# A change to a kernel

A Trainium2 kernel in raw Bass. Each change is traced through the code before it is run; then its result is given, and at the end why.

## The inputs

The reference program's inputs, by name, type and shape:

~~~text
x: float32 [8, 56, 512]
ctx_4096: float32 [8, 1500, 512]
mask_BxSxS2_ff0: float32 [8, 56, 1500]
g_xattn: float32 [1]
g_ffn: float32 [1]
L0_xattn_wq: float32 [512, 4096]
L0_xattn_wk: float32 [512, 1024]
L0_xattn_wv: float32 [512, 1024]
L0_xattn_wo: float32 [4096, 512]
L0_ffn_A: float32 [4, 16, 512]
L0_ffn_B: float32 [4, 512, 16]
L0_ffn_Wr: float32 [4, 512]
~~~

## The kernel

This version passes the check below. Parts that the changes do not touch are left out, as marked.

~~~python
from contextlib import ExitStack
import numpy as np
import concourse.bass as bass
from concourse import mybir
from concourse.alu_op_type import AluOpType as ALU
ACT = mybir.ActivationFunctionType
F32 = mybir.dt.float32
F32R = mybir.dt.float32r
AX_X = mybir.AxisListType.X
P = 128
B, SQ, D = 8, 56, 512
SK = 1500
HKV, REP, DH = 8, 4, 128
DC = D // P
HALF = DH // 2
TOK = B * SQ
ROWS = 2 * SQ
NTT = TOK // ROWS
HALVES = REP // 2
GQ = REP * SQ
GW = REP * DH
ST = 125
NT = SK // ST
SC = 500
NC = SK // SC
CT = SC // ST
PAIR = 2 * DH
VT = NT // 2
PT = NT // 2
STAGE_TILES = NT // 2
HEAD_TILES = REP * TOK // D
STAGE_RING = STAGE_TILES + HEAD_TILES
BANK = 512
RING = 2
PT_SLOTS = 3
EXPERTS, RANK = 4, 16
ER = EXPERTS * RANK
# ... lines 38 to 40 left out
PASSES = ((0, 0), (1, 0), (0, 1))
V_AHEAD = 4
V_REST = VT - V_AHEAD
SCORES = HALVES * NC
K_ITEMS = HKV * NC
SV_ITEMS = HKV * SCORES + (HKV // 2) * VT
T_ITEMS = HKV * PT + NT
PE_STEP = {
    "even": ("K00 S0 S1 K01 K02 S2 S3 K03 K10 S4 S5 K11 K12 K13 V40 K20 T0 T1 K21 V41 K22 T2 K23 PV0 V50 T3 PV1 T4 "
             "V51 PV2 T5 PV3 PV4 PV5"),
    "odd": ("S0 S1 K00 K01 S2 S3 K02 K03 S4 S5 K10 K11 K12 K13 K20 K21 T0 K22 T1 K23 T2 PV0 V00 T3 V01 PV1 PV2 V10 "
# ... lines 52 to 58 stand in the diff
ACT_STEP = {
    "even": "exp0 swap0 exp1 swap1 Q K0 T0 T1 V4 T2 swap2 T3 T4 V5 T5 K1 K2 out",
# ... lines 61 to 67 stand in the diff
    "even": ("mask0 mask1 mask2 mask3 max0 mask4 mask5 max1 cos0 sin0 rot0 cos1 T0 T1 sin1 rot1 norm T2 Q V4 inv cos2 T3 "
             "sin2 T4 rot2 V5 T5 out"),
    "odd": ("mask0 mask1 mask2 max0 mask3 mask4 mask5 max1 norm cos0 sin0 inv T0 rot0 T1 T2 cos1 V0 sin1 rot1 T3 T4 Q V1 "
# ... lines 71 to 81 stand in the diff
        digits = word[len(what):]
        numbers = tuple(int(x) for x in digits) if what in ("K", "V") else (int(digits),) if digits else (0,)
        yield what, numbers
def t_fills(table, kind):
    return [(what, n) for what, (n, *_) in tasks(table[kind]) if what in ("C", "T")]
# ... lines 87 to 92 stand in the diff
def k_item(b, g, c=0):
    return b * K_ITEMS + g * NC + c
def sv_item(b, g, i=0):
    return b * SV_ITEMS + (V_AHEAD + (g // 2) * (2 * SCORES + VT) + (g % 2) * (SCORES + V_REST) + i)
def v_fill(g, m):
    return m - (0 if g % 2 else V_AHEAD)
def t_item(b, g, j, last):
    return b * T_ITEMS + (NT + g * PT + t_place(step_kind(g, last), "T", j))
def c_item(b, m):
    return b * T_ITEMS + (NT + (HKV - 1) * PT + t_place("turn", "C", m))
def wait_apart(eng, sem, value, passed):
    eng.wait_ge(sem, value)
    eng.sem_inc(passed, 1)
class Shared:
    def __init__(self, nc, ctx):
        def sb(name, shape, dt=F32):
            return ctx.enter_context(nc.sbuf_tensor(name, shape, dt))
        def sem(name):
            return ctx.enter_context(nc.semaphore(name))
        self.ident = sb("ident", [P, P])
        self.w = [[sb(f"{n}_{h}", [P, DC, HKV * DH], F32R) for h in ("hi", "lo")] for n in ("wk", "wv")]
        self.stage = sb("stage", [P, STAGE_TILES, D])
        self.w_stage = [self.stage[:, n * (STAGE_TILES // 2):n * (STAGE_TILES // 2) + 2, :].rearrange("p t d -> p (t d)") for n in range(2)]
        self.tables = sb("k_tables", [P, 2, SK])
        self.mask_t = sb("mask_t", [ROWS, SK])
# ... lines 118 to 129 stand in the diff
        self.wo_loaded = [sem(f"wo_loaded{i}") for i in range(2)]
        self.attn_hi, self.attn_lo, self.wo_hi, self.wo_lo = (
            sem(n) for n in ("attn_hi_ready", "attn_lo_ready", "wo_hi_ready", "wo_lo_ready"))
    def output_operands(self, context_halves):
        heads = dict(u=2, h=REP)
        self.attn_s = [half[:, :, :].rearrange("p c s -> p (c s)")[:, 0:2 * REP * TOK].rearrange(
            "p (u h b s) -> p u h b s", b=B, **heads) for half in context_halves]
        self.wo_s = [half[:, :, :].rearrange("p c n -> p (c n)").rearrange("p (u h n) -> p u h n", **heads)
# ... lines 138 to 145 stand in the diff
    slot = m % STAGE_RING
    sp.dma_start(shared.c_slots[slot], ctx_v[bass.ds(b, 1), m].rearrange("b p d -> p (b d)")).then_inc(shared.stage_loaded[slot], 16)
def load_mask(sp, shared, mask, b):
    for r in range(2):
        sp.dma_start(shared.mask_t[r * SQ:(r + 1) * SQ, :],
                     mask[bass.ds(b, 1)].rearrange("b s n -> (b s) n")).then_inc(shared.mask_loaded, 16)
# ... lines 152 to 157 stand in the diff
def query_part(nc, ctx, shared, x, wq, wk, wv, ctx_in, mask, q_cos, q_sin, k_cos, k_sin, q_dram):
    ident, w = shared.ident, shared.w
    w_hi, w_lo, q_stored = shared.w_hi, shared.w_lo, shared.q_stored
    def sb(name, shape, dt=F32):
        return ctx.enter_context(nc.sbuf_tensor(name, shape, dt))
    def sem(name):
        return ctx.enter_context(nc.semaphore(name))
# ... lines 165 to 171 left out
    xT = [sb(f"xT_{n}", [P, DC, TOK], F32R) for n in ("hi", "lo")]
    wq_raw = sb("wq_raw", [P, 2, DC, GW])
    wq_s = [sb(f"wq_{n}", [P, 2, DC, GW], F32R) for n in ("hi", "lo")]
    cos_t = sb("q_cos_t", [P, SQ])
# ... lines 176 to 182 stand in the diff
    wq_loaded = [sem(f"wq_loaded{i}") for i in range(2)]
    wq_first = [sem(f"wq_first{h}") for h in range(REP)]
# ... lines 185 to 191 left out
        sem(n) for n in ("q_ready", "q_free", "q_swapped", "q_sined", "q_cosined", "q_rotated"))
# ... lines 193 to 195 left out
    pairs = HKV // 2
    heads2 = 2 * REP
    block = ctx.enter_context(nc.Block())
    @block.sync
    def _(sp):
# ... lines 201 to 205 left out
        for t in range(NTT):
            sp.dma_start(x_tok[:, t, :], x_v[:, t]).then_inc(x_loaded[t], 16)
        for h in range(REP):
# ... lines 209 to 215 left out
        def two_groups(i, last):
            for u in range(2):
                if not last:
                    sp.wait_ge(wq_hi, i * 2 + (u + 1))
                    wait_apart(sp, wq_lo, i * 2 + (u + 1), sp_passed)
                    src = wq_v[:, :, bass.ds(i * (2 * GW) + (2 + u) * GW, GW)]
                    sp.dma_start(wq_raw[:, u], src).then_inc(wq_loaded[u], 16)
                sp.wait_ge(w_lo, i * 2 + (u + 1))
                if not last:
                    sp.dma_start(shared.w_stage[u],
                                 w_v[u][bass.ds(i + 1, 1)].rearrange("c p n -> p (c n)")).then_inc(shared.w_loaded[u], 16)
                else:
                    for m in range(u * (STAGE_TILES // 2), (u + 1) * (STAGE_TILES // 2)):
                        load_context(nc, sp, shared, context_views(ctx_in), 0, m)
        sp.wait_ge(first_lo, REP)
        with sp.Fori(0, pairs - 1) as i:
            two_groups(i, False)
        for n, table in enumerate((k_cos, k_sin)):
            sp.dma_start(shared.tables[:, n], table).then_inc(shared.tables_loaded, 16)
        load_mask(sp, shared, mask, 0)
        two_groups(pairs - 1, True)
        sp.wait_ge(q_stored[0], 16 * (pairs + 1))
    @block.gpsimd
    def _(pool):
# ... lines 240 to 246 left out
        def two_groups(i, last):
            for u in range(2):
                if not (last and u == 1):
                    wq_low(i * 2 + (u + 1), 1 - u)
                pool.wait_ge(w_hi, i * 2 + (u + 1))
                nc.gpsimd.tensor_tensor(w[u][1][:, bass.ds(i, 1), :], shared.w_stage[u][:, None, :],
                                        f32(w[u][0][:, bass.ds(i, 1), :]), ALU.subtract).then_inc(w_lo, 1)
# ... lines 254 to 262 left out
    def _(act):
# ... lines 264 to 268 left out
        for c in range(DC):
# ... lines 270 to 273 left out
            nc.scalar.activation(xT[0][:, c, :], xT_banks[:, c, 0:TOK], ACT.Copy).then_inc(xT_hi, 1)
        def two_groups(i, first, last):
            for u in range(2):
                if not (last and u == 1):
                    split_wq(i * 2 + (u + 1), 1 - u)
                act.wait_ge(shared.w_loaded[u], i * 16 + 16)
                nc.scalar.activation(w[u][0][:, bass.ds(i, 1), :], shared.w_stage[u][:, None, :],
                                     ACT.Copy).then_inc(w_hi, 1)
                for hh in range(REP):
                    act.wait_ge(q_ready, i * heads2 + (u * REP + hh + 1))
                    act.wait_ge(q_sined, i * heads2 + (u * REP + hh + 1))
                    for lo in range(2):
                        nc.scalar.activation(xT_banks[lo * HALF:(lo + 1) * HALF, hh, 0:TOK],
                                             q_banks[(1 - lo) * HALF:(2 - lo) * HALF, hh, 0:TOK], ACT.Copy).then_inc(q_swapped, 1)
                    if hh == 1 and not (first and u == 0):
                        store_group(i * 2 + (u - 1), 1 - u)
        def store_group(n, u):
            act.wait_ge(q_rotated, (n + 1) * REP)
# ... lines 292 to 299 left out
    def _(pe):
        pe.wait_ge(ident_ready, 1)
        for c in range(DC):
            for t in range(NTT):
                if c == 0:
                    pe.wait_ge(xn_ready, t + 1)
                mm = nc.tensor.transpose(xT_banks[:, c, t * ROWS:(t + 1) * ROWS], xn[:, t, c * P:(c + 1) * P],
                                         ident[0:ROWS, 0:ROWS])
            mm.then_inc(xT_banked, 1)
        def two_groups(i):
            for u in range(2):
                pe.wait_ge(wq_lo, i * 2 + (u + 1))
                for hh in range(REP):
                    pe.wait_ge(q_free, i * heads2 + (u * REP + hh + 1))
                    if u == 0:
                        pe.wait_ge(first_lo, hh + 1)
                    for c in range(DC):
                        if u == 0 and hh == 0:
                            pe.wait_ge(xT_lo, c + 1)
                        for n, (a, m) in enumerate(PASSES):
                            mm = nc.tensor.matmul(q_banks[:, hh, 0:TOK], wq_s[a][:, u, c, hh * DH:(hh + 1) * DH],
                                                  xT[m][:, c, :], start=(c == 0 and n == 0),
                                                  stop=(c == DC - 1 and n == len(PASSES) - 1))
                    mm.then_inc(q_ready, 1)
        with pe.Fori(0, pairs) as i:
            two_groups(i)
    @block.vector
    def _(dve):
        dve.sem_inc(q_free, REP)
        dve.sem_inc(q_sined, REP)
        for t in range(NTT):
            dve.wait_ge(x_loaded[t], 16)
# ... lines 332 to 343 left out
        for c in range(DC):
            dve.wait_ge(xT_hi, c + 1)
            nc.vector.tensor_tensor(xT[1][:, c, :], xT_banks[:, c, 0:TOK], f32(xT[0][:, c, :]),
                                    ALU.subtract).then_inc(xT_lo, 1)
        dve.wait_ge(tables_loaded, 32)
        cos_b = cos_t[:, None, :].broadcast_to([P, B, SQ])
        sin_b = sin_t[:, None, :].broadcast_to([P, B, SQ])
        def two_groups(i):
            for u in range(2):
                dve.wait_ge(q_stored[u], i * 16 + 16)
                for hh in range(REP):
                    n = u * REP + hh
                    s = hh % 2
                    bank = q_banks[:, hh, 0:TOK].rearrange("p (b s) -> p b s", b=B)
                    dve.wait_ge(q_swapped, i * (2 * heads2) + 2 * (n + 1))
                    nc.vector.tensor_tensor(q_sine[:, s], xT_banks[:, hh, 0:TOK].rearrange("p (b s) -> p b s", b=B),
                                            sin_b, ALU.mult).then_inc(q_sined, 1)
                    nc.vector.tensor_tensor(bank, bank, cos_b, ALU.mult).then_inc(q_cosined, 1)
                    dve.wait_ge(q_sined, i * heads2 + (REP + n + 1))
                    dve.wait_ge(q_cosined, i * heads2 + (n + 1))
                    nc.vector.tensor_tensor(q_rot[u][:, :, hh, :], bank, q_sine[:, s], ALU.add).then_inc(q_rotated, 1)
                    dve.wait_ge(q_rotated, i * heads2 + (n + 1))
                    dve.sem_inc(q_free, 1)
        with dve.Fori(0, pairs) as i:
            two_groups(i)
def attention_part(nc, ctx, shared, cT, ctx_in, mask, wo, q_dram, inv_dram, attn_dram):
    ident, stage, w, tables, mask_t = shared.ident, shared.stage, shared.w, shared.tables, shared.mask_t
    stage_loaded, attn, attn_stored = shared.stage_loaded, shared.attn, shared.attn_stored
    def sb(name, shape, dt=F32):
        return ctx.enter_context(nc.sbuf_tensor(name, shape, dt))
    def ps(name, n):
        return ctx.enter_context(nc.psum_tensor(name, [P, n, BANK], F32))
    def sem(name):
        return ctx.enter_context(nc.semaphore(name))
    def halves(name, shape):
        return [sb(f"{name}_{h}", shape, F32R) for h in ("hi", "lo")]
# ... lines 380 to 386 left out
    chunk_max = sb("chunk_max", [ROWS, HALVES, NC])
    neg_max = sb("neg_max", [ROWS, HALVES])
    row_sum = sb("row_sum", [ROWS, HALVES])
    inv_sum = sb("inv_sum", [ROWS, HALVES])
# ... lines 391 to 397 stand in the diff
    k_ready, k_swapped, k_free, k_sined, k_rotated, k_hi, k_lo = (
        sem(n) for n in ("k_ready", "k_swapped", "k_free", "k_sined", "k_rotated", "k_hi_ready", "k_lo_ready"))
# ... lines 400 to 406 left out
    steps2 = HKV // 2
# ... lines 408 to 413 left out
    block = ctx.enter_context(nc.Block())
    @block.sync
    def _(sp):
        def load_q(b, g):
            sp.dma_start(q_raw[:, g % 2], q_dram[g, :, bass.ds(b, 1)].rearrange("p b n -> p (b n)")).then_inc(q_loaded[g % 2], 16)
        for s in range(2):
            sp.sem_inc(attn_stored[s], 16)
# ... lines 421 to 428 left out
        def store_attn(b, g):
            wait_apart(sp, attn_ready, b * HKV + (g + 1), sp_passed)
            u = (g - 1) % 2
            sp.dma_start(attn_dram[(g - 1) % HKV, :, bass.ds(b + (g > 0), 1)].rearrange("p b n -> p (b n)"), attn[:, u]).then_inc(attn_stored[u], 16)
        def batch(b, last):
            if not last:
                wait_apart(sp, t_ready, t_item(b, 0, 0, last) + 1, sp_passed)
            for g in range(HKV):
                if g == HKV - 1 and not last:
                    for m in range(STAGE_RING, NT):
                        wait_apart(sp, t_ready, c_item(b, m - STAGE_RING) + 1, sp_passed)
                        load_context(nc, sp, shared, ctx_v, b + 1, m)
                    wait_apart(sp, sv_free, RING + sv_item(b, g, SCORES), sp_passed)
                    load_mask(sp, shared, mask, b + 1)
# ... lines 443 to 453 stand in the diff
                    sp.dma_start(inv_dram[g].rearrange("h r -> r h"), inv_sum[:, :]).then_inc(inv_stored, 16)
                wait_apart(sp, inv_stored, b * (16 * HKV) + 16 * (g + 1), sp_passed)
                sp.dma_start(inv_b[:, :], inv_dram[g:g + 1].rearrange("g h r -> g (h r)").broadcast_to([P, GQ])).then_inc(inv_loaded, 16)
                if g + 2 < HKV or not last:
                    wait_apart(sp, q_lo, b * HKV + (g + 1), sp_passed)
# ... lines 459 to 464 stand in the diff
        sp.sem_inc(inv_loaded, 16)
# ... lines 466 to 471 stand in the diff
        def k_low(item, s, c):
            pool.wait_ge(k_hi, item + 1)
            nc.gpsimd.tensor_tensor(k[1][:, c * SC:(c + 1) * SC], k_rot[:, s], f32(k[0][:, c * SC:(c + 1) * SC]),
                                    ALU.subtract).then_inc(k_lo, 1)
        for c in range(NC):
            k_low(k_item(0, 0, c), c % 2, c)
# ... lines 478 to 488 stand in the diff
        def k_exchange(item, s):
            act.wait_ge(k_ready, item + 1)
            if not isinstance(item, int) or item >= 2:
                act.wait_ge(k_rotated, item - 1)
            for lo in range(2):
                nc.scalar.activation(k_swap[lo * HALF:(lo + 1) * HALF, s],
                                     k_banks[(1 - lo) * HALF:(2 - lo) * HALF, s, 0:SC], ACT.Copy).then_inc(k_swapped, 1)
# ... lines 496 to 498 left out
        def c_high(item, s, m):
            act.wait_ge(t_ready, item + 1)
            nc.scalar.activation(cT[0][:, :, m * ST:(m + 1) * ST],
                                 t_banks[:, s, 0:DC * ST].rearrange("p (c s) -> p c s", c=DC), ACT.Copy).then_inc(t_hi, 1)
        def q_high(b, g):
            n = g % 2
            act.wait_ge(q_loaded[n], b * (16 * steps2) + 16 * (g // 2 + 1))
            nc.scalar.activation(q[0][:, :], q_raw[:, n], ACT.Copy).then_inc(q_hi, 1)
        def v_high(item, m):
            act.wait_ge(sv_ready, item + 1)
            nc.scalar.activation(v[0][:, 2 * m:2 * m + 2, :],
                                 sv_banks[0:ST, m % 2, :].rearrange("p (t n) -> p t n", t=2), ACT.Copy).then_inc(v_hi, 1)
        for what, (n, *_) in tasks(ACT_STEP["first"]):
            if what == "Q":
# ... lines 513 to 518 left out
                k_high(n, n % 2, n)
            if what == "V":
                v_high(n, n)
# ... lines 522 to 528 stand in the diff
                if what == "exp":
                    act.wait_ge(max_ready, b * (HKV * HALVES) + (g * HALVES + n + 1))
                    nc.scalar.activation(prob[n][:, :], prob[n][:, :], ACT.Exp, bias=neg_max[:, n:n + 1],
                                         accum_out=row_sum[:, n:n + 1]).then_inc(p_ready, 1)
                if what == "Q":
# ... lines 534 to 536 left out
                if what == "K":
                    k_high(kn + n, s, n)
                if what == "out":
# ... lines 540 to 548 stand in the diff
                    c_high(c_item(b, n), t_bank, n)
                if what == "T":
                    act.wait_ge(t_ready, t_item(b, g, n, last) + 1)
                    nc.scalar.activation(pT[:, n % PT_SLOTS, :, 0, :],
                                         t_banks[0:ST, t_bank, 0:2 * GQ].rearrange("p (t n) -> p t n", t=2),
                                         ACT.Copy).then_inc(t_hi, 1)
        with act.Fori(0, B - 1) as b:
            for g in range(HKV):
                step(b, g, False)
        for g in range(HKV):
            step(B - 1, g, True)
    @block.tensor
    def _(pe):
        def k_part(item, s, g, c, d, context_item):
            if d == 0:
                pe.wait_ge(k_free, item + 1)
                if context_item is not None:
                    pe.wait_ge(t_free, context_item + (RING + 1))
            for n, (a, m) in enumerate(PASSES):
                mm = nc.tensor.matmul(k_banks[:, s, 0:SC], w[0][a][:, d, g * DH:(g + 1) * DH],
                                      cT[m][:, d, c * SC:(c + 1) * SC], start=(d == 0 and n == 0),
                                      stop=(d == DC - 1 and n == len(PASSES) - 1))
            if d == DC - 1:
                mm.then_inc(k_ready, 1)
        def v_part(item, g, m, t, context_item):
            if t == 0:
                pe.wait_ge(sv_free, item + 1)
            if context_item is not None:
                pe.wait_ge(t_free, context_item + (RING + 1))
            tile = 2 * m + t
            for d in range(DC):
                for n, (a, mv) in enumerate(PASSES):
                    mm = nc.tensor.matmul(sv_banks[0:ST, m % 2, t * PAIR:(t + 1) * PAIR],
                                          cT[a][:, d, tile * ST:(tile + 1) * ST], w[1][mv][:, d, g * DH:g * DH + PAIR],
                                          start=(d == 0 and n == 0), stop=(d == DC - 1 and n == len(PASSES) - 1))
            if t == 1:
                mm.then_inc(sv_ready, 1)
        def c_transposes(b, item, s, m):
            pe.wait_ge(t_free, item + 1)
            c_stage_ready(pe, b, m)
            for d in range(DC):
                mm = nc.tensor.transpose(t_banks[:, s, d * ST:(d + 1) * ST], c_tile(m)[:, d * P:(d + 1) * P],
                                         ident[0:ST, 0:ST])
            mm.then_inc(t_ready, 1)
        def scores(b, g, i):
            h, c = divmod(i, NC)
            if i == 0:
                pe.wait_ge(q_lo, b * HKV + (g + 1))
            pe.wait_ge(sv_free, sv_item(b, g, i) + 1)
            if h == 0:
                pe.wait_ge(k_lo, k_item(b, g, c) + 1)
            for n, (a, m) in enumerate(PASSES):
                mm = nc.tensor.matmul(sv_banks[0:ROWS, i % 2, 0:SC], q[a][:, h * ROWS:(h + 1) * ROWS],
                                      k[m][:, c * SC:(c + 1) * SC], start=(n == 0), stop=(n == len(PASSES) - 1))
            mm.then_inc(sv_ready, 1)
        def transposes(b, g, s, j, last):
            pe.wait_ge(t_free, t_item(b, g, j, last) + 1)
            if j == 0:
                pe.wait_ge(p_ready, b * (HKV * HALVES) + (g + 1) * HALVES)
            for t in range(2):
                for h in range(HALVES):
                    col = t * GQ + h * ROWS
                    mm = nc.tensor.transpose(t_banks[0:ST, s, col:col + ROWS],
                                             prob[h][:, (2 * j + t) * ST:(2 * j + t + 1) * ST], ident[0:ROWS, 0:ROWS])
            mm.then_inc(t_ready, 1)
        def weigh(b, g, j, last):
            if j == 0:
                pe.wait_ge(o_free, b * HKV + (g + 1))
            pe.wait_ge(t_free, t_item(b, g, j, last) + (RING + 1))
            if g % 2 == 0 and j >= V_AHEAD:
                pe.wait_ge(sv_free, sv_item(b, g, SCORES + v_fill(g, j)) + (RING + 1))
            for t in range(2):
                first, final = j == 0 and t == 0, j == PT - 1 and t == 1
                for a in ((1, 0) if final else (0, 1)):
                    probs = pT[:, j % PT_SLOTS, t].rearrange("p h n -> p (h n)")[:, 0:(2 - a) * GQ]
                    mm = nc.tensor.matmul(o_banks[:, g % 2, 0:(2 - a) * GQ],
                                          v[a][:, 2 * j + t, (g % 2) * DH:(g % 2 + 1) * DH], probs,
                                          start=(first and a == 0), stop=(final and a == 0), skip_group_check=True)
            if j == PT - 1:
                mm.then_inc(o_ready, 1)
        for what, n in tasks(PE_STEP["first"]):
# ... lines 630 to 635 left out
        def step(b, g, last):
            kind = step_kind(g, last)
            turn = kind == "turn"
            for what, n in tasks(PE_STEP[kind]):
                if what in ("C", "T"):
                    t_bank = t_place(kind, what, *n) % 2
                if what == "S":
                    scores(b, g, *n)
                if what == "K":
                    k_part(k_item(b, g + 1, n[0]), ((g + 1) * NC + n[0]) % 2, (g + 1) % HKV, *n,
                           c_item(b, (n[0] + 1) * CT - 1) if turn else None)
                if what == "V":
                    v_part(sv_item(b, g, SCORES + v_fill(g, n[0])), (g + g % 2) % HKV, *n,
                           c_item(b, 2 * n[0] + n[1]) if turn else None)
                if what == "C":
                    c_transposes(b + 1, c_item(b, *n), t_bank, *n)
                if what == "T":
# ... lines 653 to 658 stand in the diff
        for g in range(HKV):
            step(B - 1, g, True)
    @block.vector
    def _(dve):
        for ring in (k_free, sv_free, t_free, o_free):
            dve.sem_inc(ring, RING)
# ... lines 665 to 667 left out
        def k_cos_part(item, s, c):
# ... lines 669 to 671 left out
            nc.vector.tensor_tensor(k_rot[:, s], k_banks[:, s, 0:SC], tables[:, 0, c * SC:(c + 1) * SC],
                                    ALU.mult).then_inc(k_free, 1)
        def k_sin_part(s, c):
            nc.vector.tensor_tensor(k_swap[:, s], k_swap[:, s], tables[:, 1, c * SC:(c + 1) * SC],
                                    ALU.mult).then_inc(k_sined, 1)
        def k_rotate(item, s):
            dve.wait_ge(k_free, item + (RING + 1))
            dve.wait_ge(k_sined, item + 1)
            nc.vector.tensor_tensor(k_rot[:, s], k_rot[:, s], k_swap[:, s], ALU.add).then_inc(k_rotated, 1)
        def c_low(item, s, m):
            dve.wait_ge(t_hi, item + 1)
            dst = slice(m * ST, (m + 1) * ST)
            nc.vector.tensor_tensor(cT[1][:, :, dst], t_banks[:, s, 0:DC * ST].rearrange("p (c s) -> p c s", c=DC),
# ... lines 685 to 688 left out
        def v_low(item, m):
            dve.wait_ge(v_hi, item + 1)
            nc.vector.tensor_tensor(v[1][:, 2 * m:2 * m + 2, :], sv_banks[0:ST, m % 2, :].rearrange("p (t n) -> p t n", t=2),
                                    f32(v[0][:, 2 * m:2 * m + 2, :]), ALU.subtract).then_inc(sv_free, 1)
        dve.wait_ge(shared.tables_loaded, 32)
        for what, (n, *_) in tasks(DVE_STEP["first"]):
            if what == "Q":
# ... lines 696 to 706 left out
        def normalise(b, g):
            dve.wait_ge(o_free, b * HKV + (RING + g))
            dve.wait_ge(inv_loaded, b * (16 * HKV) + 16 * (g + 1))
            dve.wait_ge(attn_stored[(g - 1) % 2], b * (16 * steps2) + 16 * (g // 2 + 1))
            nc.vector.tensor_tensor(attn[:, (g - 1) % 2], o_sum[:, :], inv_b[:, :], ALU.mult).then_inc(attn_ready, 1)
        def step(b, g, last):
            kn = k_item(b, g + 1)
            if g == 0:
                dve.wait_ge(shared.mask_loaded, b * 32 + 32)
            kind = step_kind(g, last)
            for what, (n, *_) in tasks(DVE_STEP[kind]):
                s = ((g + 1) * NC + n) % 2
                if what in ("C", "T"):
                    t_bank = t_place(kind, what, n) % 2
                if what == "mask":
                    h, c = divmod(n, NC)
                    wait_apart(dve, sv_ready, sv_item(b, g, n) + 1, dve_passed)
                    nc.vector.tensor_tensor_reduce(prob[h][:, c * SC:(c + 1) * SC], sv_banks[0:ROWS, n % 2, 0:SC],
                                                   mask_t[:, c * SC:(c + 1) * SC], 1.0, LOWEST, ALU.add, ALU.max,
                                                   chunk_max[:, h, c:c + 1]).then_inc(sv_free, 1)
                if what == "max":
                    dve.wait_ge(sv_free, sv_item(b, g, (n + 1) * NC) + RING)
                    nc.vector.tensor_reduce(neg_max[:, n:n + 1], chunk_max[:, n, :], AX_X, ALU.max,
                                            negate=True).then_inc(max_ready, 1)
                if what == "inv":
# ... lines 732 to 734 left out
                if what == "Q":
# ... lines 736 to 746 left out
                if what == "T":
                    dve.wait_ge(t_hi, t_item(b, g, n, last) + 1)
                    nc.vector.tensor_tensor(pT[:, n % PT_SLOTS, :, 1, :],
                                            t_banks[0:ST, t_bank, 0:2 * GQ].rearrange("p (t n) -> p t n", t=2),
                                            f32(pT[:, n % PT_SLOTS, :, 0, :]), ALU.subtract).then_inc(t_free, 1)
                if what == "out":
                    dve.wait_ge(o_lo_copied, b * HKV + (g + 1))
# ... lines 754 to 765 stand in the diff
                         ACT.Copy).then_inc(shared.attn_hi, 1)
def wo_high(nc, act, shared, n, u):
    act.wait_ge(shared.wo_loaded[u], (n - u) * 8 + 16)
    nc.scalar.activation(shared.wo_s[0][:, u], shared.wo_raw[u], ACT.Copy).then_inc(shared.wo_hi, 1)
def attn_low(nc, eng, ops, shared, n, u):
    eng.wait_ge(shared.attn_hi, n + 1)
    ops.tensor_tensor(shared.attn_s[1][:, u].rearrange("p h b s -> p b h s"), shared.attn_raw[u],
                      f32(shared.attn_s[0][:, u]).rearrange("p h b s -> p b h s"), ALU.subtract).then_inc(shared.attn_lo, 1)
def wo_low(nc, eng, ops, shared, n, u):
# ... lines 775 to 780 stand in the diff
    def sem(name):
        return ctx.enter_context(nc.semaphore(name))
    ident, attn_s, wo_s = shared.ident, shared.attn_s, shared.wo_s
# ... lines 784 to 790 left out
    arT = sb("arT", [P, DC, ER + EXPERTS])
    b_raw = sb("b_raw", [P, DC, EXPERTS, RANK])
# ... lines 793 to 798 left out
    yT = sb("yT", [P, NTT, DC, ROWS])
# ... lines 800 to 807 left out
    gates = sb("gates", [ROWS, NTT, EXPERTS])
    total = sb("total", [ROWS, NTT])
# ... lines 810 to 820 stand in the diff
    yT_banked, yT_ready, z_banked, z_ready = sem("yT_banked"), sem("yT_ready"), sem("z_banked"), sem("z_ready")
    gate_steps, earlier_steps, exp_ready, mid_ready = sem("gate_steps"), sem("earlier_steps"), sem("exp_ready"), sem("mid_ready")
    midT_banked, midT_ready, delta_ready, res_ready, stored = (
        sem(n) for n in ("midT_banked", "midT_ready", "delta_ready", "res_ready", "stored"))
    x_v = x.rearrange("(t b) s d -> (b s) t d", t=NTT)
    out_v = out.rearrange("(t b) s d -> (b s) t d", t=NTT)
    pairs = HKV // 2
    SMALL = 16 * (4 + DC)
# ... lines 829 to 843 stand in the diff
            sp.dma_start(ar[ER:ER + EXPERTS, :], wr).then_inc(small_loaded, 16)
            for n, gate in enumerate((g_xattn, g_ffn)):
                sp.dma_start(gate_raw[:, n:n + 1], gate.rearrange("(a n) -> a n", a=1).broadcast_to([ROWS, 1])).then_inc(small_loaded, 16)
# ... lines 847 to 853 stand in the diff
        sp.wait_ge(stored, 16 * NTT)
    @block.gpsimd
    def _(pool):
# ... lines 857 to 861 left out
    def _(act):
        def y_transposed(t):
# ... lines 864 to 872 stand in the diff
                attn_high(nc, act, shared, i * 2 + u, u)
        act.wait_ge(small_loaded, SMALL)
        nc.scalar.activation(tanh_g[:, :], gate_raw[:, :], ACT.Tanh).then_inc(tanh_ready, 1)
# ... lines 876 to 884 left out
        y_transposed(3)
        act.wait_ge(gate_steps, 4)
# ... lines 887 to 911 stand in the diff
            mm = nc.tensor.transpose(yT_banks[:, 0, c * n:(c + 1) * n], ar[:, c * P:(c + 1) * P], ident[0:n, 0:n])
        mm.then_inc(small_banked, 1)
# ... lines 914 to 925 stand in the diff
            pe.wait_ge(yn_ready, t + 1)
            for c in range(DC):
                mm = nc.tensor.transpose(yT_banks[:, t, c * ROWS:(c + 1) * ROWS], yn[:, t, c * P:(c + 1) * P], ident[0:ROWS, 0:ROWS])
            mm.then_inc(yT_banked, 1)
        def mid_and_logits(t):
            pe.wait_ge(yT_ready, t + 1)
            for c in range(DC):
                mm = nc.tensor.matmul(acc[0:ROWS, 0, t * n:(t + 1) * n], yT[:, t, c], arT[:, c, :],
                                      start=(c == 0), stop=(c == DC - 1))
            mm.then_inc(z_banked, 1)
# ... lines 936 to 941 left out
        for t in range(NTT):
            mm = nc.tensor.transpose(yT_banks[0:ER, 0, t * ROWS:(t + 1) * ROWS], mid[:, t].rearrange("p e r -> p (e r)"), ident[0:ROWS, 0:ROWS])
        mm.then_inc(midT_banked, 1)
        pe.wait_ge(midT_ready, 1)
        for t in range(NTT):
# ... lines 947 to 959 stand in the diff
        nc.vector.tensor_copy(bT[:, :], yT_banks[0:ER, 1, :]).then_inc(small_copied, 1)
        dve.wait_ge(x_loaded, 16)
        dve.wait_ge(tanh_ready, 1)
        for t in range(NTT):
            dve.wait_ge(acc_done, t + 1)
            nc.vector.scalar_tensor_tensor(out=y[:, t], in0=acc[0:ROWS, t, :], scalar=tanh_g[:, 0:1], in1=x_tok[:, t],
                                           op0=ALU.mult, op1=ALU.add).then_inc(y_ready, 1)
            dve.wait_ge(y_ready, t + 1)
# ... lines 968 to 977 left out
        nc.vector.tensor_copy(z[:, :, :], acc[0:ROWS, 0, 0:NTT * (ER + EXPERTS)].rearrange("p (t n) -> p t n", t=NTT)).then_inc(z_ready, 1)
# ... lines 979 to 1010 left out
        nc.vector.tensor_copy(midT[:, :], yT_banks[0:ER, 0, 0:TOK]).then_inc(midT_ready, 1)
        for t in range(NTT):
            dve.wait_ge(delta_ready, t + 1)
            nc.vector.scalar_tensor_tensor(out=res[:, t], in0=acc[0:ROWS, t, :], scalar=tanh_g[:, 1:2], in1=y[:, t],
                                           op0=ALU.mult, op1=ALU.add).then_inc(res_ready, 1)
def flamingo_block(nc, x, ctx_in, mask, g_xattn, g_ffn, wq, wk, wv, wo, a_in, b_in, wr,
                   q_cos, q_sin, k_cos, k_sin, out):
    q_dram = nc.dram_tensor("q_by_head", (HKV, P, B, GQ), F32).ap()
    attn_dram = nc.dram_tensor("attn_by_head", (HKV, P, B + 1, GQ), F32).ap()
    inv_dram = nc.dram_tensor("inv_by_head", (HKV, HALVES, ROWS), F32).ap()
    with ExitStack() as whole:
        shared = Shared(nc, whole)
        with ExitStack() as ctx:
            query_part(nc, ctx, shared, x, wq, wk, wv, ctx_in, mask, q_cos, q_sin, k_cos, k_sin, q_dram)
        cT = [whole.enter_context(nc.sbuf_tensor(f"cT_{h}", [P, DC, SK], F32R)) for h in ("hi", "lo")]
# ... lines 1026 to 1059 left out
~~~

## The check

Each version is built for the chip and then run in the instruction-level simulator with its race detector on. The run must end, and the outputs must be finite and agree with the reference within bounds. A version can fail by a data race, a semaphore race, a deadlock, NaN or inf, wrong values, a read of memory that it has not written, or a refusal by the build. The simulator fills memory that was never written with NaN and refuses most reads of bytes that still belong to an earlier tile. The race detector takes semaphore waits and drains, with what follows from them, as order. Queue order serves between TensorE's matmuls and transposes, except in the row-tile case below; on another engine it does not order a compute instruction's write after an earlier compute instruction's read, whatever the distance. It also counts as data races, when nothing orders them, two engines on one PSUM bank and 32-partition quadrant, reads included; two matmuls from different row tiles of one tiling mode into one bank and quadrant; and two Pool instructions in which different Q7 cores both read or both write the same 16 partitions, the cores being counted from each operand's start partition. A wait on an engine's compute instruction covers its earlier compute instructions. Most reads of SBUF or PSUM bytes last written under another tensor's name are refused, padding included.

## Change 1, to the kernel above

~~~diff
--- before.py
+++ after.py
@@ -52,7 +52,7 @@
             "T4 V11 PV3 V20 V21 T5 V30 V31 PV4 PV5"),
     "turn": ("C0 C1 S0 S1 C2 C3 S2 S3 C4 C5 K00 S4 K01 S5 C6 C7 K02 K03 C8 C9 K10 K11 C10 C11 K12 K13 T0 T1 K20 K21 "
              "K22 PV0 K23 T2 V00 T3 V01 PV1 T4 PV2 V10 PV3 V11 T5 V20 V21 V30 V31 PV4 PV5"),
-    "last": "S0 S1 S2 S3 S4 S5 T0 T1 T2 PV0 T3 PV1 T4 PV2 T5 PV3 PV4 PV5",
+    "last": "S0 S1 S2 S3 S4 S5 O0 T0 T1 T2 PV0 T3 PV1 T4 PV2 T5 PV3 PV4 PV5 O1",
     "first": ("C0 C1 C2 V00 C3 V01 C4 K00 C5 K01 K02 C6 K03 V10 C7 V11 C8 K10 C9 K11 C10 K12 C11 K13 V20 K20 K21 "
               "K22 K23 V21 V30 V31"),
 }
@@ -61,7 +61,8 @@
     "odd": "exp0 swap0 exp1 swap1 T0 T1 Q T2 T3 V0 T4 swap2 K0 V1 K1 T5 V2 V3 K2 out",
     "turn": ("C0 C1 C2 C3 C4 C5 exp0 C6 C7 exp1 C8 C9 swap0 C10 C11 T0 swap1 T1 Q T2 K0 T3 swap2 V0 T4 V1 V2 T5 K1 "
              "V3 K2 out"),
-    "last": "wo0 exp0 exp1 attn0 T0 T1 T2 T3 T4 T5 out",
+    "pre": "exp0 swap0 exp1 swap1 Q K0 T0 T1 V4 T2 swap2 T3 wo0 T4 V5 T5 K1 K2 attn0 out",
+    "last": "exp0 exp1 wo1 attn1 T0 T1 T2 T3 T4 T5 out wo2 attn2",
     "first": "C0 C1 C2 C3 V0 C4 C5 C6 swap0 C7 V1 C8 C9 K0 C10 C11 swap1 Q K1 swap2 V2 K2 V3",
 }
 DVE_STEP = {
@@ -71,11 +72,13 @@
             "cos2 T5 sin2 V2 rot2 V3 out"),
     "turn": ("C0 C1 mask0 mask1 C2 C3 mask2 mask3 max0 C4 C5 mask4 mask5 max1 norm C6 C7 C8 C9 cos0 C10 C11 T0 sin0 rot0 "
              "inv cos1 T1 T2 T3 T4 Q V0 sin1 cos2 V1 rot1 sin2 T5 rot2 V2 V3 out"),
-    "last": "mask0 mask1 mask2 max0 mask3 mask4 mask5 max1 norm inv T0 T1 T2 T3 T4 T5 out",
+    "last": "mask0 mask1 mask2 max0 mask3 mask4 mask5 max1 norm inv O1 T0 T1 T2 T3 T4 T5 out",
     "first": "C0 C1 C2 C3 V0 C4 C5 C6 cos0 sin0 C7 V1 rot0 C8 C9 C10 C11 cos1 sin1 rot1 Q cos2 sin2 V2 rot2 V3",
 }
 def step_kind(g, last):
     return ("last" if last else "turn") if g == HKV - 1 else ("odd" if g % 2 else "even")
+def act_kind(g, last):
+    return "pre" if last and g == HKV - 2 else step_kind(g, last)
 def tasks(order):
     for word in order.split():
         what = word.rstrip("0123456789")
@@ -87,6 +90,7 @@
 def t_place(kind, what, n):
     fills = t_fills(PE_STEP, kind)
     assert fills == t_fills(ACT_STEP, kind) == t_fills(DVE_STEP, kind)
+    assert t_fills(ACT_STEP, "pre") == t_fills(ACT_STEP, "even")
     return fills.index((what, n))
 def f32(ap):
     return ap.bitcast(F32)
@@ -118,12 +122,14 @@
         self.head_rows = sb("head_rows", [P, B, REP, SQ])
         head_tiles = self.head_rows[:, :, :, :].rearrange("p b h s -> p (b h s)")[:, 0:HEAD_TILES * D].rearrange("p (t d) -> p t d", d=D)
         self.c_slots = [(self.stage if n < STAGE_TILES else head_tiles)[0:ST, n % STAGE_TILES, :] for n in range(STAGE_RING)]
+        self.low_banks = ctx.enter_context(nc.psum_tensor("low_banks", [P, 2 * RING, BANK], F32))
         self.k_work = sb("k_work", [P, max(4 * SC, REP * D)])
         self.attn = sb("attn", [P, 2, GQ])
         self.stage_loaded = [sem(f"stage_loaded{i}") for i in range(STAGE_RING)]
         self.w_loaded = [sem(f"w_loaded{i}") for i in range(2)]
         self.tables_loaded, self.mask_loaded = sem("k_tables_loaded"), sem("mask_loaded")
         self.w_hi, self.w_lo = sem("w_hi_ready"), sem("w_lo_ready")
+        self.group_done = sem("group_done")
         self.q_stored = [sem(f"q_stored{i}") for i in range(2)]
         self.attn_stored = [sem(f"attn_stored{i}") for i in range(2)]
         self.attn_loaded = [sem(f"attn_loaded{i}") for i in range(2)]
@@ -138,8 +144,8 @@
                      for half in self.w[0]]
         self.wo_raw = [flat[:, 0:REP * D].rearrange("p (h n) -> p h n", h=REP)
                        for flat in (self.stage[:, :, :].rearrange("p u n -> p (u n)"), self.k_work[:, :])]
-        self.attn_raw = [self.tables[:, :, :].rearrange("p u n -> p (u n)")[:, 0:REP * TOK].rearrange(
-            "p (b h s) -> p b h s", b=B, h=REP), self.head_rows[:, :, :, :]]
+        self.attn_raw = [self.head_rows[:, :, :, :], self.tables[:, :, :].rearrange("p u n -> p (u n)")[:, 0:REP * TOK].rearrange(
+            "p (b h s) -> p b h s", b=B, h=REP)]
 def context_views(ctx_in):
     return ctx_in.rearrange("b (t p) d -> b t p d", p=ST)
 def load_context(nc, sp, shared, ctx_v, b, m):
@@ -152,6 +158,12 @@
 def load_wo(sp, shared, wo, g, u):
     sp.dma_start(shared.wo_raw[u], wo.rearrange("(g h p) n -> g p h n", h=REP, p=P)[bass.ds(g, 1)].rearrange(
         "g p h n -> p (g h) n")).then_inc(shared.wo_loaded[u], 16)
+def output_loads(sp, shared, wo, attn_dram, i, passed):
+    for u in range(2):
+        sp.wait_ge(shared.attn_lo, i * 2 + (u + 1))
+        wait_apart(sp, shared.wo_lo, i * 2 + (u + 1), passed)
+        load_wo(sp, shared, wo, i * 2 + (2 + u), u)
+        load_attn(sp, shared, attn_dram, i * 2 + (2 + u), u)
 def load_attn(sp, shared, attn_dram, g, u):
     sp.dma_start(shared.attn_raw[u].rearrange("p b h s -> p (b h s)"),
                  attn_dram[bass.ds(g, 1), :, 1:B + 1].rearrange("g p b n -> p (g b n)")).then_inc(shared.attn_loaded[u], 16)
@@ -176,7 +188,7 @@
     sin_t = sb("q_sin_t", [P, SQ])
     q_sine = sb("q_sine", [P, 2, B, SQ])
     q_rot = [sb("q_rot", [P, B, REP, SQ]), shared.head_rows]
-    xT_banks = ctx.enter_context(nc.psum_tensor("xT_banks", [P, DC, BANK], F32))
+    xT_banks = shared.low_banks
     q_banks = ctx.enter_context(nc.psum_tensor("q_banks", [P, REP, BANK], F32))
     sp_passed = sem("q_sp_passed")
     x_loaded, tables_loaded = [sem(f"x_loaded{t}") for t in range(NTT)], sem("q_tables_loaded")
@@ -391,7 +403,8 @@
     inv_b = sb("inv_b", [P, GQ])
     o_lo = sb("o_lo", [P, GQ])
     o_sum = sb("o_sum", [P, GQ])
-    k_banks, sv_banks, t_banks, o_banks = ps("k_banks", RING), ps("sv_banks", RING), ps("t_banks", RING), ps("o_banks", RING)
+    k_banks, sv_banks = shared.low_banks[:, 0:RING], shared.low_banks[:, RING:2 * RING]
+    t_banks, o_banks = ps("t_banks", RING), ps("o_banks", RING)
     q_loaded = [sem(f"q_loaded{i}") for i in range(2)]
     sp_passed, dve_passed = sem("sp_passed"), sem("dve_passed")
     sv_ready, sv_free, v_hi = sem("sv_ready"), sem("sv_free"), sem("v_hi_ready")
@@ -443,11 +456,9 @@
                 if g == HKV - 1 and last:
                     sp.wait_ge(k_lo, k_item(b, g, NC - 1) + 1)
                     sp.wait_ge(sv_ready, sv_item(b, g - 1, SCORES + v_fill(g - 1, VT - 1)) + 1)
-                    for u in range(2):
-                        sp.wait_ge(attn_stored[u], 16 * (b * steps2 + 2 + u))
-                        load_attn(sp, shared, attn_dram, u, u)
-                        if u == 0:
-                            load_wo(sp, shared, wo, 1, 1)
+                    sp.wait_ge(attn_stored[1], 16 * (b * steps2 + 3))
+                    load_wo(sp, shared, wo, 1, 1)
+                    load_attn(sp, shared, attn_dram, 1, 1)
                 store_attn(b, g)
                 wait_apart(sp, inv_ready, b * (HKV * HALVES) + (g + 1) * HALVES, sp_passed)
                 with nc.allow_non_contiguous_dma("224 numbers"):
@@ -459,6 +470,9 @@
                     load_q(b + (g + 2) // HKV, (g + 2) % HKV)
                 if g == 1 and last:
                     load_wo(sp, shared, wo, 0, 0)
+                if g == 2 and last:
+                    sp.wait_ge(attn_stored[0], 16 * (b * steps2 + 2))
+                    load_attn(sp, shared, attn_dram, 0, 0)
                 if not last:
                     for m in range(2 * g, min(2 * g + 2, STAGE_RING)):
                         load_context(nc, sp, shared, ctx_v, b + 1, m)
@@ -466,6 +480,7 @@
         with sp.Fori(0, B - 1) as b:
             batch(b, False)
         batch(B - 1, True)
+        output_loads(sp, shared, wo, attn_dram, 0, sp_passed)
         store_attn(B, 0)
     @block.gpsimd
     def _(pool):
@@ -478,11 +493,12 @@
         def batch(b, last):
             for g in range(1, HKV + 1 - last):
                 for c in range(NC):
+                    if last and g == HKV - 1 and c == 1:
+                        wo_low(nc, pool, nc.gpsimd, shared, 0, 0)
                     k_low(k_item(b, g, c), (g * NC + c) % 2, c)
         with pool.Fori(0, B - 1) as b:
             batch(b, False)
         batch(B - 1, True)
-        wo_low(nc, pool, nc.gpsimd, shared, 0, 0)
         attn_low(nc, pool, nc.gpsimd, shared, 0, 0)
     @block.scalar
     def _(act):
@@ -522,7 +538,7 @@
         def step(b, g, last):
             kn = k_item(b, g + 1)
             kind = step_kind(g, last)
-            for what, (n, *_) in tasks(ACT_STEP[kind]):
+            for what, (n, *_) in tasks(ACT_STEP[act_kind(g, last)]):
                 s = ((g + 1) * NC + n) % 2
                 if what in ("C", "T"):
                     t_bank = t_place(kind, what, n) % 2
@@ -540,9 +556,11 @@
                     act.wait_ge(o_ready, b * HKV + (g + 1))
                     nc.scalar.activation(o_lo[:, :], o_banks[:, g % 2, GQ:2 * GQ], ACT.Copy).then_inc(o_lo_copied, 1)
                 if what == "wo":
-                    wo_high(nc, act, shared, n, n)
+                    if n == 2:
+                        act.wait_ge(shared.group_done, 1)
+                    wo_high(nc, act, shared, n, n % 2)
                 if what == "attn":
-                    attn_high(nc, act, shared, n, n)
+                    attn_high(nc, act, shared, n, n % 2)
                 if what == "V":
                     v_high(sv_item(b, g, SCORES + v_fill(g, n)), n)
                 if what == "C":
@@ -653,6 +671,11 @@
                     transposes(b, g, t_bank, *n, last)
                 if what == "PV":
                     weigh(b, g, *n, last)
+                if what == "O":
+                    if n[0] == 0:
+                        pe.wait_ge(k_free, k_item(b, g, NC - 1) + (RING + 1))
+                        pe.wait_ge(sv_free, sv_item(b, g, SCORES - 1) + (RING + 1))
+                    project_group(nc, pe, shared, n[0], n[0], n[0] == 0)
         with pe.Fori(0, B - 1) as b:
             for g in range(HKV):
                 step(b, g, False)
@@ -754,12 +777,15 @@
                     nc.vector.tensor_tensor(o_sum[:, :], o_banks[:, g % 2, 0:GQ], o_lo[:, :], ALU.add).then_inc(o_free, 1)
                 if what == "norm":
                     normalise(b, g)
+                if what == "O":
+                    split_low(nc, dve, shared, n, n)
         with dve.Fori(0, B - 1) as b:
             for g in range(HKV):
                 step(b, g, False)
         for g in range(HKV):
             step(B - 1, g, True)
         normalise(B, 0)
+        split_low(nc, dve, shared, 2, 0)
 def attn_high(nc, act, shared, n, u):
     act.wait_ge(shared.attn_loaded[u], (n - u) * 8 + 16)
     nc.scalar.activation(shared.attn_s[0][:, u].rearrange("p h b s -> p b h s"), shared.attn_raw[u],
@@ -775,6 +801,23 @@
     eng.wait_ge(shared.wo_hi, n + 1)
     ops.tensor_tensor(shared.wo_s[1][:, u], shared.wo_raw[u], f32(shared.wo_s[0][:, u]),
                       ALU.subtract).then_inc(shared.wo_lo, 1)
+def split_low(nc, dve, shared, n, u):
+    wo_low(nc, dve, nc.vector, shared, n, u)
+    attn_low(nc, dve, nc.vector, shared, n, u)
+def project(nc, shared, t, h, u, first, last):
+    for n, (a, m) in enumerate(PASSES):
+        mm = nc.tensor.matmul(shared.low_banks[0:ROWS, t, :],
+                              shared.attn_s[a][:, u, h].rearrange("p b s -> p (b s)")[:, t * ROWS:(t + 1) * ROWS],
+                              shared.wo_s[m][:, u, h, :], start=(first and n == 0),
+                              stop=(last and n == len(PASSES) - 1), skip_group_check=True)
+    return mm
+def project_group(nc, pe, shared, g, u, first=False):
+    pe.wait_ge(shared.attn_lo, g + 1)
+    pe.wait_ge(shared.wo_lo, g + 1)
+    for h in range(REP):
+        for t in range(NTT):
+            mm = project(nc, shared, t, h, u, first and h == 0, False)
+    mm.then_inc(shared.group_done, 1)
 def output_part(nc, ctx, shared, x, wo, a_in, b_in, wr, g_xattn, g_ffn, attn_dram, out):
     def sb(name, shape, dt=F32):
         return ctx.enter_context(nc.sbuf_tensor(name, shape, dt))
@@ -810,11 +853,11 @@
     inv_total = sb("inv_total", [ROWS, NTT])
     mid = sb("mid", [ROWS, NTT, EXPERTS, RANK])
     midT = sb("midT", [ER, TOK])
-    acc = ctx.enter_context(nc.psum_tensor("acc", [P, NTT, BANK], F32))
+    acc = shared.low_banks
     yT_banks = ctx.enter_context(nc.psum_tensor("yT_banks", [P, NTT, BANK], F32))
     sp_passed = sem("o_sp_passed")
-    x_loaded, small_loaded = sem("o_x_loaded"), sem("small_loaded")
-    group_done, acc_done, tanh_ready, y_ready = sem("group_done"), sem("acc_done"), sem("tanh_ready"), sem("y_ready")
+    x_loaded, small_loaded, group_done = sem("o_x_loaded"), sem("small_loaded"), shared.group_done
+    acc_done, tanh_ready, y_ready = sem("acc_done"), sem("tanh_ready"), sem("y_ready")
     stats_ready, mv_ready, var_ready, std_ready, rstd_ready, yn_ready = (
         sem(f"o_{n}_ready") for n in ("stats", "mv", "var", "std", "rstd", "yn"))
     small_banked, small_copied = sem("small_banked"), sem("small_copied")
@@ -829,15 +872,8 @@
     block = ctx.enter_context(nc.Block())
     @block.sync
     def _(sp):
-        def two_groups(i):
-            for u in range(2):
-                sp.wait_ge(shared.attn_lo, i * 2 + (u + 1))
-                wait_apart(sp, shared.wo_lo, i * 2 + (u + 1), sp_passed)
-                load_wo(sp, shared, wo, i * 2 + (2 + u), u)
-                load_attn(sp, shared, attn_dram, i * 2 + (2 + u), u)
         for u in range(2):
             sp.wait_ge(shared.attn_stored[u], 16 * (B * (HKV // 2) + 1 + u))
-        two_groups(0)
         sp.dma_start(x_tok[:, :, :], x_v).then_inc(x_loaded, 16)
         with nc.allow_non_contiguous_dma("small operands"):
             sp.dma_start(ar[0:ER, :], a_in.rearrange("e r f -> (e r) f")).then_inc(small_loaded, 16)
@@ -847,7 +883,7 @@
             for c in range(DC):
                 sp.dma_start(b_raw[:, c], b_in[:, c * P:(c + 1) * P, :].rearrange("e o r -> o e r")).then_inc(small_loaded, 16)
         with sp.Fori(1, pairs - 1) as i:
-            two_groups(i)
+            output_loads(sp, shared, wo, attn_dram, i, sp_passed)
         for t in range(NTT):
             sp.wait_ge(res_ready, t + 1)
             sp.dma_start(out_v[:, t], res[:, t]).then_inc(stored, 16)
@@ -864,9 +900,10 @@
             act.wait_ge(yT_banked, t + 1)
             nc.scalar.activation(yT[:, t], yT_banks[:, t, 0:DC * ROWS].rearrange("p (c n) -> p c n", c=DC),
                                  ACT.Copy).then_inc(yT_ready, 1)
-        wo_high(nc, act, shared, 1, 1)
-        attn_high(nc, act, shared, 1, 1)
-        with act.Fori(1, pairs) as i:
+        act.wait_ge(group_done, 2)
+        wo_high(nc, act, shared, 3, 1)
+        attn_high(nc, act, shared, 3, 1)
+        with act.Fori(2, pairs) as i:
             for u in range(2):
                 act.wait_ge(group_done, i * 2 + (u - 1))
                 wo_high(nc, act, shared, i * 2 + u, u)
@@ -887,25 +924,9 @@
         nc.scalar.activation(exps[:, :, :], shifted[:, :, :], ACT.Exp).then_inc(exp_ready, 1)
     @block.tensor
     def _(pe):
-        def project(t, h, u, first, last):
-            for n, (a, m) in enumerate(PASSES):
-                mm = nc.tensor.matmul(acc[0:ROWS, t, :],
-                                      attn_s[a][:, u, h].rearrange("p b s -> p (b s)")[:, t * ROWS:(t + 1) * ROWS],
-                                      wo_s[m][:, u, h, :], start=(first and n == 0),
-                                      stop=(last and n == len(PASSES) - 1), skip_group_check=True)
-            return mm
-        def group(g, u, first=False):
-            pe.wait_ge(shared.attn_lo, g + 1)
-            pe.wait_ge(shared.wo_lo, g + 1)
-            for h in range(REP):
-                for t in range(NTT):
-                    mm = project(t, h, u, first and h == 0, False)
-            mm.then_inc(group_done, 1)
-        group(0, 0, True)
-        group(1, 1)
         with pe.Fori(1, pairs - 1) as i:
             for u in range(2):
-                group(i * 2 + u, u)
+                project_group(nc, pe, shared, i * 2 + u, u)
         pe.wait_ge(small_loaded, SMALL)
         n = ER + EXPERTS
         for c in range(DC):
@@ -914,12 +935,12 @@
         for c in range(DC):
             mm = nc.tensor.transpose(yT_banks[0:ER, 1, c * P:(c + 1) * P], b_raw[:, c].rearrange("p e r -> p (e r)"), ident[:, :])
         mm.then_inc(small_banked, 1)
-        group(HKV - 2, 0)
+        project_group(nc, pe, shared, HKV - 2, 0)
         pe.wait_ge(shared.attn_lo, HKV)
         pe.wait_ge(shared.wo_lo, HKV)
         for t in range(NTT):
             for h in range(REP):
-                mm = project(t, h, 1, False, h == REP - 1)
+                mm = project(nc, shared, t, h, 1, False, h == REP - 1)
             mm.then_inc(acc_done, 1)
         pe.wait_ge(small_copied, 2)
         def transpose_y(t):
@@ -947,13 +968,10 @@
             nc.tensor.matmul(acc[0:ROWS, t, :], midT[:, t * ROWS:(t + 1) * ROWS], bT[:, :], start=True, stop=True).then_inc(delta_ready, 1)
     @block.vector
     def _(dve):
-        def split_group(n, u):
-            wo_low(nc, dve, nc.vector, shared, n, u)
-            attn_low(nc, dve, nc.vector, shared, n, u)
-        split_group(1, 1)
-        with dve.Fori(1, pairs) as i:
+        split_low(nc, dve, shared, 3, 1)
+        with dve.Fori(2, pairs) as i:
             for u in range(2):
-                split_group(i * 2 + u, u)
+                split_low(nc, dve, shared, i * 2 + u, u)
         dve.wait_ge(small_banked, 1)
         nc.vector.tensor_copy(arT[:, :, :], yT_banks[:, 0, 0:DC * (ER + EXPERTS)].rearrange("p (c n) -> p c n", c=DC)).then_inc(small_copied, 1)
         dve.wait_ge(small_banked, 2)
~~~

### Trace

1. Hunks in order.
- PE_STEP "last" gains O0 and O1. ACT gets a "pre" list with wo0 and attn0; its "last" list gets wo1, attn1, wo2 and attn2. DVE "last" gains O1.
- `act_kind` selects "pre" for g=6 of the last batch, and `t_place` gains an assert.
- Shared gains `low_banks` (4 PSUM banks) and `group_done`.
- `attn_raw` swaps: slot 0 is head_rows, slot 1 is tables.
- `output_loads` becomes a function.
- xT_banks, k_banks, sv_banks and acc become views of low_banks.
- SP loads attn 0 at g=2 and wo 1 / attn 1 at g=7, then calls `output_loads(..., 0, ...)`.
- Pool moves wo_low(0) between two k_low calls; attn_low(0) stays after the batch.
- ACT, PE and DVE get the new tasks, and DVE ends with split_low(2,0).
- The output part starts its loops later.

2. PSUM space and builder asserts. The query part has 4+4 banks, attention 4+2+2, output 4+4, so each is 8. The "pre" T fills are T0..T5 in order, equal to "even". O words yield (0,) or (1,), which the PE branch reads as `n[0]` and DVE as n. Both close.

3. Is head_rows free for attn 0 at g=2? Its context slots are transposed in the turn of batch 6, and batch 7 issues no `load_context`. SP has waited q_lo of batch 7, produced by DVE after its C tasks, which followed t_hi and t_ready. For the DRAM side, attn_stored[0] starts at 16, gains 4·16 per batch, and reaches 16·29 before batch 7 and 16·30 after the g=1 store. The wait `16 * (b * steps2 + 2)` is 16·30. The g=3 store is not issued yet, so only the right increments meet it.

4. Does wo0 overwrite wk while group 7's K still reads it? wo_s slot 0 is d=0,1 of w[0]. PE "even" places K23 before T3, and ACT has waited T3 (and swap2, on k_ready) before wo0. Closed. attn0 writes cT hi columns 0..1791 flat; the last readers are V50 and V51, and ACT's V5 waits sv_ready before attn0. Closed.

5. SP at g=7 waits `k_lo` for item (7,2), then loads k_work and tables. Their last DVE users precede that item. attn_stored[1] is 16·29 before batch 7, then 30 and 31 after g=0 and g=2, matching `b * steps2 + 3`. The g=4 store needed a normalise that waited for the g=2 store, so mixed partial counts cannot satisfy this wait.

6. Can O0 write banks 0..3? It waits k_free for item (7,2) and sv_free for item (7,5), each +3, which means all DVE reads have finished. ACT's k_banks reads end with swap2, whose result DVE multiplies before rot2 and hence before mask5. No later S, K or V task touches low_banks. `start` is true only for h=0, n=0, once per bank, so groups 0 and 1 accumulate properly.

7. Deadlock around the new tasks: O0 needs Pool's attn_low(0), which needs attn_hi 1 from the pre step and the Pool's own k_low queue. k_low(7,1) needs K1, after wo0. wo1 needs SP's load, which needs k_lo(7,2). wo2 needs group_done 1 and wo_loaded[0] = 32, from output_loads after SP's g=7 work. ACT's out comes before wo2, so DVE's out and normalise do not depend on it. No cycle.

8. Who increments `wo_lo`? n=0 is Pool, n=1 is DVE. Pool's wo_low(0) is queued before k_low(7,1) and k_low(7,2). SP waits for k_lo(7,2), then loads wo 1; ACT wo1 follows, then wo_hi 2, then DVE's wo_low(1). A wait on an engine's compute instruction covers its earlier compute instructions, so Pool's increment precedes DVE's. `wo_lo` is ordered.

9. Does the same chain cover `attn_lo`? Pool issues
`attn_low(nc, pool, nc.gpsimd, shared, 0, 0)` after `batch(B - 1, True)`, so after k_low(7,2). The k_lo value SP waits on therefore does not cover it. DVE's O1 runs attn_low(1,1), whose wait is `eng.wait_ge(shared.attn_hi, n + 1)` = 2. ACT attn1 rests on attn_loaded[1], from SP's load after k_lo(7,2). None includes the Pool's attn_low(0). DVE's prior tasks (mask, max, norm, inv) depend on S0..S5, the exps and SP's earlier traffic. O0 comes after S5 on PE, and no DVE task before O1 waits on O0. Lines 732 to 734 of inv are left out; inv's inputs (row_sum, exp) come from ACT and give no reason for a Pool dependency.

10. Consequence in numbers. `attn_lo` is 0. Pool's attn_low(0) and DVE's attn_low(1) may each take it to 1. PE's O0 executes `pe.wait_ge(shared.attn_lo, g + 1)` with 1, which either increment can meet. If DVE comes first, PE reads attn_s[1] slot 0 while Pool writes it. SP's `sp.wait_ge(shared.attn_lo, i * 2 + (u + 1))` with 1 has the same ambiguity, and then loads over head_rows, which Pool reads. Before the change DVE's split of group 1 stood in the next block; that separation is gone. The GPSIMD page of the Trainium skill puts a two-input op at roughly half VectorE's rate, so Pool's op is also not short.

11. Remaining places. split_low(2,0) waits wo_hi and attn_hi 3, after group_done 1 on ACT, so its increments follow group 0. Output loops: ACT and DVE do 3, then 4..7; PE does 2..5, 6, 7; SP loads 4..7. Group 2 and 3 stores completed before SP's output_loads, because normalise(7,7) and normalise(7,6) waited attn_stored at 16·32 and SP waited attn_ready. These close.

12. Weighing. Spaces, values and progress hold. One fault stands: two unordered producers of `attn_lo` against a wait for 1. It exists on every schedule as a missing order, and the semaphore hazard is met before the data hazards that follow from it. The forecast is a semaphore race on attn_lo at O0; the residual doubt is whether a left-out wait orders DVE behind Pool.

Verdict before the run: it fails with a semaphore race (chance of passing: 15 in 100).

### Result

The version failed with a semaphore race.

~~~text
SemaphoreRace: DVE (I-8027) increments semaphore 125:attn_lo_ready from 1 to 2 and is not ordered after PE (I-6168)'s wait for it >= 1, which can be met by Pool (I-1333) (incremented it to 1) and also by this update: on hardware the wait may pass after either.
~~~

## Trying a fix

Steps 9 and 10 found this fault: Pool (I-1333) is `attn_low` of group 0, PE (I-6168) the `attn_lo` wait of O0, and DVE (I-8027) the increment from 1 to 2 in O1. A repair must order DVE's increment behind Pool's; a wait in DVE's O branch does so, also for SP's wait.

~~~diff
--- before.py
+++ after.py
@@ -779,4 +779,5 @@
                     normalise(b, g)
                 if what == "O":
+                    dve.wait_ge(shared.attn_lo, n)
                     split_low(nc, dve, shared, n, n)
         with dve.Fori(0, B - 1) as b:
~~~

In O1 `n` is 1, so DVE raises `attn_lo` to 2 only after Pool's counted increment; the waits for 1 on PE and SP become unambiguous, and `wo_lo` gains the same order. Pool's `attn_low` needs attn0 and k_low of group 7, neither of which needs O1, so no cycle should appear. No space or count changes. The residual risk is a second fault in the later output loops or in left-out lines. Chance of passing: 85 in 100.

The patched version passed the check.

The run confirms that the wait at O1 closes the reported race and that no further fault shows; the patched version was not run on a chip. It cures the fault, with slightly more order than needed: standing before `split_low`, the wait also holds DVE's `wo_low` of group 1, which may no longer overlap Pool's `attn_low` of group 0. The order on `wo_lo` that the try says is gained, DVE's increment after Pool's, already came through `k_lo`, as step 8 shows. The try's "must" is too strict: with a semaphore of its own for DVE's increment, the waits for 1 on PE and SP would also have been unambiguous.

## Why change 1 failed

An increment that a wait did not count is safe when it is ordered after that wait, or after the increments the wait counted. Before the change, the block boundary kept DVE's split of group 1 behind Pool's.

A chip could be harmed too: the Trainium skill's page "Trainium Architecture — The Big Picture" says engines run in parallel and synchronise only through semaphores. If DVE finishes first, PE's wait can pass, and PE may read `attn_s[1]` slot 0 before Pool has completed it (not run).

The trace in hindsight. Steps 9 and 10 decided it, and they hold. Rechecked: `attn_stored` waits of 16·30, 16·31 and 16·32, `wo_loaded[0]` at 32, and the +3 ring waits. Step 3 rests partly on left-out lines for who raises `q_lo`. The last sentence of step 1 holds only for the loops of ACT and DVE; those of SP and PE start at 1 as before. The result settles step 12's doubt that an unprinted wait might order DVE behind Pool. Step 10's further hazard, SP reloading `head_rows` while Pool reads it, has the same cause; the patched version does not have it, since `attn_lo` >= 1 then implies Pool's increment.

To carry over. When work that raises a shared counting semaphore moves to an earlier place on a second engine, check for each counter separately that the moved increment is ordered after every wait that does not count it, or after the increments which that wait counts. Of an engine's own compute instructions, a wait on one of them covers only that one and those before it, so it may order `wo_lo` and still miss `attn_lo`.
